# Two gated banded triangle-product layers over a pair tensor

A Trainium2 kernel in Tile, and a series of changes to it. Each change is traced through the code, then its result is given.

The kernel runs two layers over a pair tensor, each a group-norm affine, a per-pixel layer norm, gated left and right projections, a banded product over rows, an output norm and a gated output projection with a residual. The generator `layer` writes the work as numbered steps: a unit of eight columns from each half is loaded to a `zp` tile, scaled, measured by `inner_stats`, normalized, transposed to a `zT` tile and projected, while earlier chunks are mixed and output. Units 3, 5, 7, 9 and 11 have a second "left" unit beside them for the near-diagonal values. Sync moves data, tensor multiplies and transposes, scalar and vector drain PSUM, and gpsimd does part of the elementwise work. `InOrder` keeps the instructions that an engine gets through `en` in the order written, and Tile adds the semaphores and gives out the slots of each pool.

## The inputs

The reference program's inputs, by name, type and shape:

~~~text
x: float32 [1, 512, 512, 64]
L0_conv_src_mask: int32 [1, 512]
L0_conv_norm_scale: float32 [64]
L0_conv_norm_bias: float32 [64]
L0_conv_Wl: float32 [64, 128]
L0_conv_bl: float32 [128]
L0_conv_Wr: float32 [64, 128]
L0_conv_br: float32 [128]
L0_conv_Wlg: float32 [64, 128]
L0_conv_blg: float32 [128]
L0_conv_Wrg: float32 [64, 128]
L0_conv_brg: float32 [128]
L0_conv_Wog: float32 [64, 128]
L0_conv_bog: float32 [128]
L0_conv_out_norm_scale: float32 [128]
L0_conv_out_norm_bias: float32 [128]
L0_conv_Wo: float32 [128, 64]
L0_conv_bo: float32 [64]
L1_conv_src_mask: int32 [1, 512]
L1_conv_norm_scale: float32 [64]
L1_conv_norm_bias: float32 [64]
L1_conv_Wl: float32 [64, 128]
L1_conv_bl: float32 [128]
L1_conv_Wr: float32 [64, 128]
L1_conv_br: float32 [128]
L1_conv_Wlg: float32 [64, 128]
L1_conv_blg: float32 [128]
L1_conv_Wrg: float32 [64, 128]
L1_conv_brg: float32 [128]
L1_conv_Wog: float32 [64, 128]
L1_conv_bog: float32 [128]
L1_conv_out_norm_scale: float32 [128]
L1_conv_out_norm_bias: float32 [128]
L1_conv_Wo: float32 [128, 64]
L1_conv_bo: float32 [64]
~~~

## The kernel

This version passes the check below.

~~~python
from contextlib import ExitStack
import concourse.bass as bass
import concourse.tile as tile
from concourse import mybir
from concourse._compat import with_exitstack
from concourse.masks import make_identity
F32 = mybir.dt.float32
I32 = mybir.dt.int32
AF = mybir.ActivationFunctionType
ALU = mybir.AluOpType
AX = mybir.AxisListType
PSUM = bass.MemoryType.PSUM
DRAM = bass.MemoryType.DRAM
P = 128
WIN = 4
NEAR = 2 * WIN + 1
S = 64
JC = 128
JW = 16
JU = 8
JQ = 4
NU = JC // JU
HB = 8
HA = 16
NA = 3
NB = 32
GN_EPS = 1e-5
LN_EPS = 1e-6
_NAMES = [
    "src_mask", "norm_scale", "norm_bias", "Wl", "bl", "Wr", "br", "Wlg", "blg", "Wrg", "brg",
    "Wog", "bog", "out_norm_scale", "out_norm_bias", "Wo", "bo",
]
def col(v: bass.AP) -> bass.AP:
    return v.rearrange("(p o) -> p o", o=1)
def row(v: bass.AP) -> bass.AP:
    return v.rearrange("(o n) -> o n", o=1)
def mid(v: bass.AP, n: int) -> bass.AP:
    p, c = v.shape
    return v.unsqueeze(1).broadcast_to([p, n, c])
def last(v: bass.AP, n: int) -> bass.AP:
    p, c = v.shape
    return v.unsqueeze(2).broadcast_to([p, c, n])
class Block:
    def __init__(self, s: int, lo: int, hi: int):
        self.s, self.lo, self.hi, self.m = s, lo, hi, hi - lo
def row_blocks(n: int) -> list:
    step = S - 2 * WIN
    starts = list(range(0, n - S, step)) + [n - S]
    blocks, done = [], 0
    for s in starts:
        hi = S if s + S == n else S - WIN
        blocks.append(Block(s, done - s, hi))
        done = s + hi
    return sorted(blocks, key=lambda b: b.m)
@with_exitstack
def tile_two_banded_layers(
    ctx: ExitStack,
    tc: tile.TileContext,
    x: bass.AP,
    layers: list,
    out: bass.AP,
):
    nc = tc.nc
    _, L, _, D = x.shape
    H = layers[0]["Wl"].shape[1]
    x, out = x[0], out[0]
    G = D // 2
    blocks = row_blocks(L)
    LH = L // 2
    const = ctx.enter_context(tc.tile_pool(name="const", bufs=1))
    sm = ctx.enter_context(tc.tile_pool(name="sm", bufs=2))
    dram = ctx.enter_context(tc.tile_pool(name="dram", bufs=1, space=DRAM))
    ps2 = ctx.enter_context(tc.tile_pool(name="ps2", bufs=2, space=PSUM))
    first = ctx.enter_context(ExitStack())
    ps = first.enter_context(tc.tile_pool(name="ps", bufs=3, space=PSUM))
    psa = first.enter_context(tc.tile_pool(name="psa", bufs=1, space=PSUM))
    mid_x = dram.tile([L, L, D], F32, name="mid_x")
    slab = S * (S + 2 * WIN) * HA
    size = H // HA * slab
    left_of = dram.tile([len(blocks), size], F32, name="left_of")
    ident = const.tile([P, P], F32, name="ident")
    make_identity(nc, ident)
    all_ones = const.tile([P, P], F32, name="all_ones")
    nc.vector.memset(all_ones, 1.0)
    ones_row = const.tile([1, P], F32, name="ones_row")
    nc.vector.memset(ones_row, 1.0)
    same = const.tile([P, D], F32, name="same")
    nc.vector.tensor_tensor(same, ident[:, :D], ident[:, D:], ALU.add)
    pair = const.tile([P, G], F32, name="pair")
    nc.vector.tensor_reduce(pair, same.rearrange("p (g t) -> p g t", t=2), AX.X, ALU.add)
    nc.vector.tensor_scalar(
        same.rearrange("p (g t) -> p g t", t=2), last(pair, 2), 1.0 / (2.0 * L * L), None, ALU.mult
    )
    def one_bank():
        return ps.tile([P, 512], F32, tag="ps", name="bank")
    def two_banks():
        return ps2.tile([P, 1024], F32, tag="ps2", name="banks")
    def rsqrt(o: bass.AP, v: bass.AP, vec=nc.vector, e=nc.vector):
        p, n = v.shape
        t, u = (
            sm.tile([P, 3 * NB], F32, tag=f"rsqrt{i}", name="rsqrt", bufs=1)[:p, :n]
            for i in range(2)
        )
        vec.tensor_scalar(
            o.bitcast(I32), v.bitcast(I32), -0.5, float(0x5F3759DF), ALU.mult, ALU.add
        )
        e.tensor_tensor(t, o, o, ALU.mult)
        e.tensor_tensor(t, t, v, ALU.mult)
        e.tensor_scalar(u, t, -10.0 / 3.0, None, ALU.add)
        e.tensor_tensor(t, t, u, ALU.mult)
        e.tensor_scalar(t, t, 5.0, None, ALU.add)
        e.tensor_tensor(o, o, t, ALU.mult)
        e.tensor_tensor(t, o, o, ALU.mult)
        e.tensor_tensor(t, t, v, ALU.mult)
        e.tensor_scalar(t, t, -27.0 / 1024.0, 0.5625, ALU.mult, ALU.add)
        e.tensor_tensor(o, o, t, ALU.mult)
    PARTS = (
        ("right", 2 * H), ("left", 2 * H), ("gate", H), ("Wo", D), ("ob", 1), ("add", 2 * D),
        ("m", LH), ("m2", LH), ("near", NEAR * JQ),
    )
    n_pack = sum(n for _, n in PARTS)
    def views(pack: bass.AP) -> dict:
        r, at = {}, 0
        for nm, n in PARTS:
            r[nm] = pack[:, at : at + n]
            at += n
        return r
    def runs(n0: int, n1: int):
        n = n0
        while n < n1:
            r, k = divmod(n, NEAR)
            m = min(NEAR - k, n1 - n)
            yield n - n0, r, k, m
            n += m
    def strided(v: bass.AP, at: int, *dims) -> bass.AP:
        return bass.AP(tensor=v.tensor, offset=v.offset + at, ap=[list(d) for d in dims])
    def fetch_layer(i: int, w: dict, tmp) -> dict:
        def new(nm: str, shape: list, dt=F32):
            f[nm] = tmp.tile(shape, dt, name=f"{nm}_{i}")
            return f[nm]
        f = {}
        load = nc.scalar.dma_start
        new("raw", [P, 5 * H])
        new("ns", [P, 1])
        new("nb", [P, 1])
        for e in range(2):
            part = slice(e * D, (e + 1) * D)
            for n, nm in enumerate(("r", "rg", "l", "lg", "og")):
                load(f["raw"][part, n * H : (n + 1) * H], w[f"W{nm}"])
            load(f["ns"][part], col(w["norm_scale"]))
            load(f["nb"][part], col(w["norm_bias"]))
        new("brow", [1, 5 * H])
        for n, nm in enumerate(("r", "rg", "l", "lg", "og")):
            load(f["brow"][:, n * H : (n + 1) * H], row(w[f"b{nm}"]))
        load(new("osc", [H, 1]), col(w["out_norm_scale"]))
        load(new("obr", [H, 1]), col(w["out_norm_bias"]))
        load(new("wo", [H, D]), w["Wo"])
        load(new("bo", [1, D]), row(w["bo"]))
        load(new("mi", [1, L], I32), w["src_mask"])
        load(new("mq", [P, JQ], I32), w["src_mask"][0].rearrange("(q r) -> q r", r=JQ))
        nc.gpsimd.memset(new("ci", [P, JQ, NEAR], I32), 0)
        load(f["ci"][1 : P - 1], strided(w["src_mask"], JQ - WIN, (JQ, P - 2), (1, JQ), (1, NEAR)))
        m = w["src_mask"]
        for r in range(JQ):
            load(f["ci"][:1, r, WIN - r :], m[:, : NEAR - WIN + r])
            load(f["ci"][P - 1 :, r, : NEAR - 1 - r], m[:, L - NEAR + 1 + r :])
        return f
    def solve_layer(i: int, f: dict, r: dict, tmp, half: bass.AP):
        raw, brow = f["raw"], f["brow"]
        nc.vector.tensor_scalar(brow, brow, 1.0 / D, None, ALU.mult)
        hb = tmp.tile([P, P], F32, tag="hb", name=f"hb{i}")
        nc.vector.tensor_scalar(hb, half, f["nb"], None, ALU.mult)
        aug = tmp.tile([P, 5 * H], F32, tag="aug", name=f"aug{i}")
        nc.vector.tensor_scalar(aug, raw, f["ns"], None, ALU.mult)
        for nm, lo, hi in (("right", 0, 2), ("left", 2, 4), ("gate", 4, 5)):
            lo, hi = lo * H, hi * H
            pm = one_bank()[:, : hi - lo]
            nc.tensor.matmul(pm, lhsT=half, rhs=aug[:, lo:hi], start=True, stop=True)
            pb = one_bank()[:, : hi - lo]
            nc.tensor.matmul(pb, lhsT=hb, rhs=raw[:, lo:hi], start=True, stop=False)
            nc.tensor.matmul(pb, lhsT=ones_row, rhs=brow[:, lo:hi], start=False, stop=True)
            nc.vector.tensor_tensor(r[nm], aug[:, lo:hi], pm, ALU.subtract)
            nc.vector.tensor_tensor(r[nm], r[nm], pb, ALU.add)
        osc = f["osc"]
        tiny = tmp.tile([H, 1], F32, tag="tiny", name=f"tiny{i}")
        nc.vector.tensor_tensor(tiny, osc, osc, ALU.mult)
        nc.vector.tensor_scalar(tiny, tiny, 1e-37, None, ALU.is_lt)
        keep_os = tmp.tile([H, 1], F32, tag="keep_os", name=f"keep_os{i}")
        nc.vector.tensor_scalar(keep_os, tiny, -1.0, 1.0, ALU.mult, ALU.add)
        nc.vector.tensor_tensor(osc, osc, keep_os, ALU.mult)
        nc.vector.tensor_scalar(tiny, tiny, 1e-18, None, ALU.mult)
        nc.vector.tensor_tensor(osc, osc, tiny, ALU.add)
        inv = tmp.tile([H, 1], F32, tag="inv", name=f"inv{i}")
        nc.vector.reciprocal(inv, osc)
        nc.vector.tensor_tensor(r["ob"], f["obr"], inv, ALU.mult)
        nc.vector.tensor_scalar(r["Wo"], f["wo"], osc, None, ALU.mult)
        pb = one_bank()
        nc.tensor.matmul(pb[:, :D], lhsT=ones_row, rhs=f["bo"], start=True, stop=True)
        add = r["add"].rearrange("p (t c) -> p t c", c=D)
        nc.vector.tensor_copy(add[:, 0, :], pb[:, :D])
        mf = tmp.tile([1, L], F32, tag="mf", name=f"mf{i}")
        nc.vector.tensor_copy(mf, f["mi"])
        pm = one_bank()
        nc.tensor.matmul(pm[:, :L], lhsT=ones_row, rhs=mf, start=True, stop=True)
        for e in range(2):
            part = slice(e * S, (e + 1) * S)
            for o in range(2):
                to = r["m"][part].rearrange("p (c n o k) -> p o c n k", n=JC // 4, o=2, k=2)[:, o]
                of = pm[part, e * LH : (e + 1) * LH].rearrange(
                    "p (c n k o) -> p o c n k", n=JC // 4, o=2, k=2
                )[:, o]
                q = JW // 4
                nc.vector.tensor_copy(to[:, :, :q], of[:, :, JC // 4 - q :])
                nc.vector.tensor_copy(to[:, :, q:], of[:, :, : JC // 4 - q])
        nc.vector.tensor_tensor(r["m2"], r["m"], r["m"], ALU.mult)
        nc.vector.tensor_copy(r["near"].rearrange("p (r k) -> p r k", k=NEAR), f["ci"])
        mq = tmp.tile([P, JQ], F32, tag="mqf", name=f"mqf{i}")
        nc.vector.tensor_copy(mq, f["mq"])
        nc.vector.tensor_tensor(mq, mq, mq, ALU.mult)
        near = r["near"].rearrange("p (r k) -> p r k", k=NEAR)
        nc.vector.tensor_tensor(near, near, last(mq, NEAR), ALU.mult)
    def shifted(i: int, r: dict, tmp):
        add = r["add"].rearrange("p (t c) -> p t c", c=D)
        if i == 0:
            bias = tmp.tile([P, G], F32, name="bias")
            nc.vector.tensor_reduce(
                bias, add[:, 0, :].rearrange("p (g t) -> p g t", t=2), AX.X, ALU.add
            )
            nc.vector.scalar_tensor_tensor(bias, bias, 0.5, total, ALU.mult, ALU.add)
            spread(shift, bias)
        op = ALU.add if i else ALU.subtract
        nc.vector.tensor_tensor(add[:, 0, :], add[:, 0, :], shift, op)
        nc.vector.tensor_copy(add[:, 1, :], add[:, 0, :])
    def spread(o: bass.AP, v: bass.AP):
        nc.vector.tensor_copy(o.rearrange("p (g t) -> p g t", t=2), last(v, 2))
    ga = const.tile([P, D], F32, name="ga")
    gb = const.tile([P, D], F32, name="gb")
    shift = const.tile([P, D], F32, name="shift")
    total = const.tile([P, G], F32, name="total")
    fewer = const.tile([P, 2 * D], F32, name="fewer")
    def group_affine(mean: bass.AP, var: bass.AP, pool):
        ve = pool.tile([P, D], F32, name="g_ve")
        nc.vector.tensor_scalar(ve, var, GN_EPS, None, ALU.add)
        rsqrt(ga, ve)
        nc.vector.scalar_tensor_tensor(gb, mean, -1.0, ga, ALU.mult, ALU.mult)
    def input_stats():
        flat = x.rearrange("h w c -> (h w) c").rearrange("(p n) c -> p n c", p=P)
        per = L * L // P
        nt = min(128, per)
        n_t = per // nt
        with tc.tile_pool(name="gnx", bufs=3) as gx, tc.tile_pool(name="gns", bufs=1) as gs:
            st = gs.tile([P, G, n_t, 6], F32, name="gn_st")
            for t in range(n_t):
                xt = gx.tile([P, nt, D], F32, name="gn_x")
                nc.sync.dma_start(xt, flat[:, t * nt : (t + 1) * nt, :])
                for g in range(G):
                    nc.vector.bn_stats(st[:, g, t, :], xt[:, :, 2 * g : 2 * g + 2])
            mv = gs.tile([P, G, 2], F32, name="gn_mv")
            for g in range(G):
                nc.vector.bn_aggr(mv[:, g, :], st[:, g, :, :].rearrange("p t s -> p (t s)"))
            pm = one_bank()
            mean = gs.tile([P, G], F32, name="gn_mean")
            nc.vector.tensor_copy(mean, mv[:, :, 0])
            nc.tensor.matmul(pm[:, :G], lhsT=all_ones, rhs=mean, start=True, stop=True)
            tot = total
            nc.vector.tensor_scalar(tot, pm[:, :G], 1.0 / P, None, ALU.mult)
            dev = gs.tile([P, G], F32, name="gn_dev")
            nc.vector.tensor_tensor(dev, mean, tot, ALU.subtract)
            nc.vector.tensor_tensor(dev, dev, dev, ALU.mult)
            nc.vector.tensor_tensor(dev, dev, mv[:, :, 1], ALU.add)
            pv = one_bank()
            nc.tensor.matmul(pv[:, :G], lhsT=all_ones, rhs=dev, start=True, stop=True)
            var = gs.tile([P, G], F32, name="gn_var")
            nc.vector.tensor_scalar(var, pv[:, :G], 1.0 / P, None, ALU.mult)
            mc = gs.tile([P, D], F32, name="gn_mc")
            vc = gs.tile([P, D], F32, name="gn_vc")
            spread(mc, tot)
            spread(vc, var)
            group_affine(mc, vc, gs)
    pack = const.tile([P, n_pack], F32, name="pack")
    spare = dram.tile([P, n_pack], F32, name="spare")
    w = views(pack)
    class InOrder:
        def __init__(self, engine):
            self.engine = engine
        def __getattr__(self, name: str):
            f = getattr(self.engine, name)
            return lambda *a, **k: tc.keep_in_program_order(f(*a, **k))
    class en:
        tensor, vector, scalar, gpsimd, sync = map(
            InOrder, (nc.tensor, nc.vector, nc.scalar, nc.gpsimd, nc.sync)
        )
    zp = ctx.enter_context(tc.tile_pool(name="zp", bufs=12))
    class Unit:
        def __init__(self, at: int, blk: Block = None, j: int = 0, near: int = None):
            self.at, self.blk, self.j, self.near = at, blk, j, near
    def load(src: bass.AP, u: Unit):
        u.z = zp.tile([P, JU, D], F32, tag="z", name="z")
        if u.near is None:
            rows = slice(u.blk.s, u.blk.s + S)
            for e, j in enumerate((u.j, LH + u.j)):
                en.sync.dma_start(u.z[e * S : (e + 1) * S], src[rows, j : j + JU, :])
            return
        spans = [(0, u.near, u.near + JU)]
        if u.near + JU > NEAR * JQ:
            spans = [(o, u.near, u.near + JQ) for o in range(0, JU, JQ)]
        for o0, n0, n1 in spans:
            for o, r, k, m in runs(n0, n1):
                z = u.z[:, o0 + o : o0 + o + m, :].rearrange("q m c -> q (m c)")
                at, q0, q1 = r * (L + 1) + k - WIN, 0, P
                pieces = []
                if r == 0 and k < WIN:
                    q0, g = 1, min(m, WIN - k)
                    pieces = [(0, 0, g, 0), (0, g, m, at + g)]
                if r == JQ - 1 and k + m > WIN + 1:
                    q1, g = P - 1, max(0, WIN + 1 - k)
                    end = (P - 1) * JQ * (L + 1) + at
                    pieces = [(P - 1, 0, g, end), (P - 1, g, m, L * L - m)]
                en.sync.dma_start(
                    z[q0:q1],
                    strided(
                        src, (q0 * JQ * (L + 1) + at) * D, (JQ * (L + 1) * D, q1 - q0), (1, m * D)
                    ),
                )
                for q, g0, g1, a in pieces:
                    if g0 < g1:
                        en.sync.dma_start(
                            z[q : q + 1, g0 * D : g1 * D],
                            strided(src, a * D, (D, 1), (1, (g1 - g0) * D)),
                        )
    def affine(u: Unit, engine):
        engine.tensor_tensor(u.z, u.z, mid(ga, JU), ALU.mult)
        engine.tensor_tensor(u.z, u.z, mid(gb, JU), ALU.add)
    def inner_stats(u: Unit, st: bass.AP, k: int):
        en.vector.bn_stats(st[:, k, :], u.z[:, 2 * k : 2 * k + 2, :].rearrange("p t c -> p c t"))
    def inner_norm(u: Unit):
        z = u.z.rearrange("p (k t) c -> p k t c", t=2)
        m = u.mean.unsqueeze(3).broadcast_to([P, JU // 2, 2, D])
        en.gpsimd.tensor_tensor(z, z, m, ALU.subtract)
        en.gpsimd.tensor_tensor(u.z, u.z, last(u.rs, D), ALU.mult)
    def transposed(u: Unit):
        u.t = ztp.tile([P, JU // 2, P], F32, tag="zT", name="zT")
        pt = one_bank()
        for k in range(JU // 2):
            en.tensor.transpose(
                pt[:, k * P : (k + 1) * P],
                u.z[:, 2 * k : 2 * k + 2, :].rearrange("p j c -> p (j c)"), ident,
            )
        en.scalar.activation(u.t.rearrange("c k p -> c (k p)"), pt, AF.Identity, bias=1.0)
        if u.near is None:
            en.sync.dma_start(later[u.at], u.t)
    def place(k: int, e: int) -> int:
        return k // 2 * 4 + 2 * e + k % 2
    def projected(u: Unit, q: int, w: bass.AP):
        pr = two_banks().rearrange("p (e k h) -> p e k h", e=2, k=JQ // 2)
        for k in range(JQ // 2):
            for e in range(2):
                part = slice(e * D, (e + 1) * D)
                en.tensor.matmul(
                    pr[:, e, k, :], lhsT=u.t[part, q // 2 + k, :], rhs=w[part],
                    start=True, stop=True,
                )
        return pr
    def right(u: Unit, q: int, w: dict):
        pr = projected(u, q, w["right"]).rearrange("p e k h -> p (e k) h")
        sg = wk.tile([P, JQ, H], F32, tag="sg", name="sg", bufs=2)
        en.scalar.activation(sg, pr[:, :, H:], AF.Sigmoid)
        en.vector.tensor_tensor(
            RO[:, :, u.c + q : u.c + q + JQ, :],
            pr[:, :, :H].rearrange("p j (h t) -> p h j t", t=2),
            sg.rearrange("p j (h t) -> p h j t", t=2), ALU.mult,
        )
    def left(u: Unit, q: int, w: dict):
        n0 = u.near + q
        pr = projected(u, q, w["left"])
        sg = wk.tile([P, JQ, H], F32, tag="sg", name="sg", bufs=2)
        sl = sg.rearrange("p j h -> p (j h)").rearrange("p (s j x) -> p s j x", j=JQ, x=HA)
        sv = sl.rearrange("p s (k e) x -> p e k s x", e=2)
        for e in range(2):
            en.scalar.activation(
                sv[:, e], pr[:, e, :, H:].rearrange("p k (s x) -> p k s x", x=HA), AF.Sigmoid
            )
        near = w["near"][:, n0 : n0 + JQ].unsqueeze(1).unsqueeze(3)
        en.gpsimd.tensor_tensor(sl, sl, near.broadcast_to([P, H // HA, JQ, HA]), ALU.mult)
        for e in range(2):
            en.vector.tensor_tensor(
                sv[:, e], pr[:, e, :, :H].rearrange("p k (s x) -> p k s x", x=HA), sv[:, e],
                ALU.mult,
            )
        for o, r, k, m in runs(n0, n0 + JQ):
            for n, b in enumerate(blocks):
                q0 = b.s // JQ
                at = n * size + (r * (S + 2 * WIN + 1) + k) * HA
                en.sync.dma_start(
                    strided(
                        left_of, at, (JQ * (S + 2 * WIN + 1) * HA, S // JQ), (slab, H // HA),
                        (1, m * HA),
                    ),
                    sl[q0 : q0 + S // JQ, :, o : o + m, :].rearrange("q s j x -> q s (j x)"),
                )
    def take_left(n: int, h: int) -> bass.AP:
        A = lp.tile([P, S, HA], F32, tag="A", name="A")
        at = n * size + h * slab + WIN * HA
        for e in range(2):
            en.sync.dma_start(
                A[e * S : (e + 1) * S].rearrange("p i h -> p (i h)"),
                strided(left_of, at, ((S + 2 * WIN) * HA, S), (1, S * HA)),
            )
        return A
    def mix(c: int, A: bass.AP, h0: int, on_scalar: list):
        j0 = c % 2 * (JC - JW)
        R = RO[:, :, j0 : j0 + JC, :]
        pb = two_banks()
        ph = pb.rearrange("i (h j) -> i h j", j=JC)
        for turn in range(2):
            for h in range(HB // 2):
                for e in range(2):
                    part = slice(e * S, (e + 1) * S)
                    hh = (turn ^ e) * (HB // 2) + h
                    en.tensor.matmul(
                        ph[part, hh, :], lhsT=A[part, :, h0 % HA + hh],
                        rhs=R[part, (h0 + hh) // 2, :, hh % 2],
                        start=True, stop=True,
                    )
        q = HB // 4
        for n in range(2):
            o = R[:, h0 // 2 + n * q : h0 // 2 + (n + 1) * q]
            v = pb.rearrange("i (h t j) -> i h j t", t=2, j=JC)[:, n * q : (n + 1) * q]
            if on_scalar[n]:
                en.scalar.copy(o, v)
            else:
                en.vector.tensor_copy(o, v)
    class Out:
        def __init__(self, blk: Block, u: Unit, m: int):
            self.blk, self.at, self.j, self.c, self.m = blk, u.at, u.j, u.c, m
    def out_stats(o: Out, st: bass.AP, k: int):
        en.vector.bn_stats(
            st[:, k, :],
            RO[:, :, o.c + 2 * k : o.c + 2 * k + 2, :].rearrange("p h j t -> p h t j"),
        )
    def solve(w: dict, ins: list, outs: list, sti, sto):
        ni, no = len(ins) * JU, len(outs) * JU
        v = sm.tile([P, 3 * NB], F32, tag="var", name="var", bufs=1)[:, : ni + no]
        r = sm.tile([P, 3 * NB], F32, tag="rs", name="rs", bufs=3)[:, : ni + no]
        if ni:
            en.vector.tensor_scalar(
                v[:, :ni].rearrange("p (k t) -> p k t", t=2), sti[:, : ni // 2, 2::3],
                1.0 / D, LN_EPS, ALU.mult, ALU.add,
            )
            for n, u in enumerate(ins):
                u.rs = r[:, n * JU : (n + 1) * JU]
        if no:
            js = slice(outs[0].m, outs[0].m + no)
            vo = v[:, ni:]
            en.vector.scalar_tensor_tensor(
                vo.rearrange("p (k t) -> p k t", t=2), sto[:, :, 2::3], 1.0 / H,
                w["m2"][:, js].rearrange("p (k t) -> p k t", t=2), ALU.mult, ALU.mult,
            )
            en.vector.tensor_scalar(vo, vo, LN_EPS, None, ALU.add)
            nm = sm.tile([P, NB], F32, tag="nm", name="nm")[:, :no]
            en.vector.tensor_scalar(
                nm.rearrange("p (k t) -> p k t", t=2), sto[:, :, 1::3], -1.0, None, ALU.mult
            )
        rsqrt(r, v, en.vector, en.gpsimd)
        if no:
            ro = r[:, ni:]
            en.gpsimd.tensor_tensor(ro, ro, w["m"][:, js], ALU.mult)
            en.gpsimd.tensor_tensor(nm, nm, ro, ALU.mult)
            for n, o in enumerate(outs):
                o.rs, o.nm = ro[:, n * JU : (n + 1) * JU], nm[:, n * JU : (n + 1) * JU]
    def norm(o: Out):
        o.on = onp.tile([P, JU, H], F32, tag="on", name="on")
        for j in range(JU):
            en.scalar.activation(
                o.on[:, j, :].rearrange("p (h t) -> p h t", t=2), RO[:, :, o.c + j, :],
                AF.Identity, bias=o.nm[:, j : j + 1], scale=o.rs[:, j : j + 1],
            )
    def recall(o: Out):
        o.t = ztg.tile([P, JU // 2, P], F32, tag="zg", name="zg")
        en.sync.dma_start(o.t, later[o.at])
    def gates(o: Out, w: dict):
        b = o.blk
        o.g = []
        pgs = [
            one_bank()[:, : 2 * JQ * b.m].rearrange("h (k p) -> h k p", p=b.m) for e in range(2)
        ]
        for e, pg in enumerate(pgs):
            part = slice(e * D, (e + 1) * D)
            en.tensor.matmul(
                pg, lhsT=w["gate"][part],
                rhs=o.t[part].rearrange("c k (e p) -> c (k e) p", e=2)[:, :, b.lo : b.hi],
                start=True, stop=True,
            )
        for pg in pgs:
            g = gp.tile([H, 2 * JQ * (S - WIN)], F32, tag="gate", name="gate")
            g = g[:, : 2 * JQ * b.m].rearrange("h (k p) -> h k p", p=b.m)
            en.scalar.activation(g, pg, AF.Sigmoid)
            o.g.append(g)
    def turned(o: Out, w: dict):
        b = o.blk
        for e in range(2):
            pt = one_bank()
            for k in range(JQ):
                en.tensor.transpose(
                    pt[:, k * P : (k + 1) * P], o.on[:, place(k, e), :], ident
                )
            zh = ZH[(2 * o.n + e) % len(ZH)]
            en.vector.scalar_tensor_tensor(
                zh[:, :, : b.m], pt.rearrange("h (k p) -> h k p", p=S)[:, :, b.lo : b.hi], w["ob"], o.g[e],
                ALU.add, ALU.mult,
            )
    def rows_of(v: bass.AP, o: Out, e: int):
        b, j = o.blk, e * LH + o.j
        return v[b.s + b.lo : b.s + b.hi, j : j + JU, :].rearrange("p (k t) c -> p k (t c)", t=2)
    def fetch(src: bass.AP, o: Out, w: dict, n: int):
        o.n, o.xr = n, XR[n % len(XR)]
        for e in range(2):
            en.sync.dma_start(o.xr[e * S : e * S + o.blk.m, :, 1 : 1 + 2 * D], rows_of(src, o, e))
    def biased(o: Out, w: dict, stats: bool):
        n = S + o.blk.m
        f = o.xr[:n, :, 1 : 1 + 2 * D]
        add = fewer if stats and o.blk.m < S - WIN else w["add"]
        en.gpsimd.tensor_tensor(f, f, mid(add[:n], JU // 2), ALU.add)
    def end(dst: bass.AP, o: Out, w: dict):
        m = o.blk.m
        po = one_bank().rearrange("i (j c) -> i j c", c=D)
        for k in range(JQ):
            for e in range(2):
                for n in range(2):
                    en.tensor.matmul(
                        po[n * S : (n + 1) * S, 2 * k + e, :],
                        lhsT=ZH[(2 * o.n + e) % len(ZH)][:, 2 * k + n, :], rhs=w["Wo"],
                        start=True, stop=True,
                    )
        f = o.xr[: S + m, :, 1 : 1 + 2 * D]
        en.vector.tensor_tensor(
            f, po[: S + m].rearrange("i (k t) c -> i k (t c)", t=2), f, ALU.add
        )
        for e in range(2):
            en.sync.dma_start(rows_of(dst, o, e), o.xr[e * S : e * S + m, :, 1 : 1 + 2 * D])
    def sums(o: Out, first: bool, final: bool):
        n = S + o.blk.m
        for k in range(JU // 2):
            for t in range(2):
                en.tensor.matmul(
                    acc[t * D : (t + 1) * D], lhsT=o.xr[:n, k, 1 + t * D : 1 + (t + 1) * D],
                    rhs=o.xr[:n, k, t * (D + 1) : (t + 1) * (D + 1)],
                    start=first and k == 0, stop=final and k == JU // 2 - 1,
                )
    def layer(src: bass.AP, dst: bass.AP, w: dict, stats: bool, then=None):
        per = LH // JC
        n_chunks = len(blocks) * per
        LAG = NU + 14
        own = NU - JW // JU
        units, outs, lefts, mixes, looks, slabs = {}, {}, {}, {}, {}, {}
        free = NA * [NU - 2]
        for c in range(n_chunks):
            b, t0 = blocks[c // per], (c + 1) * NU
            for k in range(NU):
                t = c * NU + k
                units[t] = u = Unit(t, blk=b, j=c % per * JC + k * JU)
                j = k * JU if c % 2 == 0 else (JC + k * JU if k < own else JC - JW + (k - own) * JU)
                u.c = j
            for f in range(NU):
                o = outs[c * NU + LAG + f] = Out(
                    b, units[c * NU + (f + own) % NU], c % per * JC + f * JU
                )
                looks.setdefault(t0 + (8 + f if f > 3 else 10 + f // 2), []).append(o)
            step = [t0 + n for n, k in enumerate((2, 1, 2, 2, 1, 2, 1, 2, 2, 1)) for _ in range(k)]
            for n, t in enumerate(step):
                mixes.setdefault(t, []).append((c, n * HB))
            for h in range(H // HA):
                slabs.setdefault(free[-NA], []).append((c, h))
                free.append(step[(h + 1) * (HA // HB) - 1] + 1)
        for n in range(0, NEAR * JQ, JU):
            t = 3 + n // JU * 2
            lefts[t] = Unit(t, near=n)
        first_t, last_t = min(outs), max(outs)
        def inputs(t: int) -> list:
            return [d[t] for d in (units, lefts) if t in d]
        loads, affines, inners = {}, {}, {}
        count = [1, 1, 2, 1, 1, 1, 2, 1, 1, 1, 1, 0, 1, 1, 1, 0]
        ahead = {}
        done = -5 - NU
        for t in range(-7 - NU, n_chunks * NU):
            for _ in range(count[t % NU]):
                ahead[done + 7] = t
                done += 1
        for t in range(n_chunks * NU):
            for u in inputs(t):
                loads.setdefault(ahead[t] - 2, []).append(u)
                affines.setdefault(ahead[t], []).append(u)
                inners.setdefault(ahead[t] + 1, []).append((t, u))
        early = [u for t in sorted(loads) for u in loads[t] if u.near is None and u.at < 7]
        for u in early:
            load(src, u)
        yield
        A, sti, sto = {}, {}, None
        for t in range(min(loads), last_t + 3):
            if then and t == max(units) + 2:
                then()
            for u in loads.get(t, []):
                if u not in early:
                    load(src, u)
            if t + 2 in outs:
                recall(outs[t + 2])
            if t + 1 in outs:
                fetch(src, outs[t + 1], w, t + 1)
            for c, h in slabs.get(t, []):
                A[c, h] = take_left(c // per, h)
            for o in looks.get(t, []):
                if sto is None:
                    sto = sm.tile([P, NB // 2, 6], F32, tag="sto", name="sto"), []
                st, os = sto
                for k in range(JU // 2):
                    out_stats(o, st[:, len(os) * (JU // 2) :], k)
                os.append(o)
            for u in affines.get(t, []):
                affine(u, en.vector if u.at < NU + 4 else en.gpsimd)
            if t in outs:
                gates(outs[t], w)
            todo = []
            for at, u in inners.get(t, []):
                key = (at + 2) // 4
                if key not in sti:
                    sti[key] = sm.tile([P, 3 * NB // 4, 6], F32, tag="sti", name="sti", bufs=3), []
                st, us = sti[key]
                n = len(us) * (JU // 2)
                u.mean = st[:, n : n + JU // 2, 1::3]
                todo += [(u, st[:, n : n + JU // 2, :], k) for k in range(JU // 2)]
                us.append(u)
            for v in todo[: len(todo) // 2]:
                inner_stats(*v)
            if t in units:
                for q in range(0, JU, JQ):
                    right(units[t], q, w)
            if t in lefts:
                for q in range(0, min(JU, NEAR * JQ - lefts[t].near), JQ):
                    left(lefts[t], q, w)
            for u in inputs(t + 2):
                inner_norm(u)
            for u in inputs(t + 1):
                transposed(u)
            if t in outs:
                turned(outs[t], w)
                biased(outs[t], w, stats)
            for v in todo[len(todo) // 2 :]:
                inner_stats(*v)
            if t - 1 in outs:
                end(dst, outs[t - 1], w)
            if stats and t - 2 in outs:
                sums(outs[t - 2], t - 2 == first_t, t - 2 == last_t)
            if t % 4 == 3:
                st, us = sti.pop((t + 5) // 4, (None, []))
                so, os = sto or (None, [])
                sto = None
                if us or os:
                    solve(w, us, os, st, so)
            if t + 1 in outs:
                norm(outs[t + 1])
            for n, (c, h0) in enumerate(mixes.get(t, [])):
                mix(c, A[c, h0 // HA], h0, [True, n + 1 < len(mixes[t])])
    class Slices:
        def __init__(self, t: bass.AP):
            self.t, self.at = t.rearrange("p j h -> p (j h)"), 0
        def tile(self, shape: list, dtype, name: str, tag: str = None) -> bass.AP:
            n = shape[1] * (shape[2] if len(shape) > 2 else 1)
            v = self.t[:, self.at : self.at + n]
            self.at += n
            return v.rearrange("p (i c) -> p i c", i=shape[1]) if len(shape) > 2 else v
    def mid_stats(sm):
        sums = sm.tile([P, 2], F32, tag="t_sums", name="t_sums")
        sq = sm.tile([P, D], F32, tag="t_sq", name="t_sq")
        for t, at in enumerate((0, D)):
            part, c = slice(t * D, (t + 1) * D), slice(1 - t, 1 - t + D)
            nc.vector.tensor_copy(sums[part, 0:1], acc[part, at : at + 1])
            nc.vector.tensor_tensor(sq[part], acc[part, c], ident[part, part], ALU.mult)
        nc.vector.tensor_reduce(sums[:, 1:2], sq, AX.X, ALU.add)
        rhs = sm.tile([P, 2, D], F32, tag="t_rhs", name="t_rhs")
        for i in range(2):
            nc.vector.tensor_scalar(rhs[:, i, :], same, sums[:, i : i + 1], None, ALU.mult)
        pm = one_bank()[:, : 2 * D]
        nc.tensor.matmul(
            pm, lhsT=all_ones, rhs=rhs.rearrange("p i c -> p (i c)"), start=True, stop=True
        )
        ev = sm.tile([P, 2 * D], F32, tag="t_ev", name="t_ev")
        nc.vector.tensor_copy(ev, pm)
        var = sm.tile([P, D], F32, tag="t_var", name="t_var")
        nc.vector.tensor_tensor(var, ev[:, :D], ev[:, :D], ALU.mult)
        nc.vector.tensor_tensor(var, ev[:, D:], var, ALU.subtract)
        nc.vector.tensor_scalar(var, var, 0.0, None, ALU.max)
        group_affine(ev[:, :D], var, sm)
    two = layer(mid_x, out, w, False)
    one = layer(x, mid_x, w, True, lambda: next(two))
    with tc.tile_pool(name="setup", bufs=1) as tmp:
        half = tmp.tile([P, P], F32, name="half")
        nc.vector.memset(half, 0.0)
        for e in range(2):
            nc.vector.memset(half[e * D : (e + 1) * D, e * D : (e + 1) * D], 1.0 / D)
        nothing = tmp.tile([P, S * (S + 2 * WIN) // 2], F32, name="nothing")
        nc.gpsimd.memset(nothing, 0.0)
        got = [fetch_layer(i, v, tmp) for i, v in enumerate(layers)]
        later_pack = tmp.tile([P, n_pack], F32, name="later_pack")
        for i, (f, r) in enumerate(zip(got, (w, views(later_pack)))):
            solve_layer(i, f, r, tmp, half)
        input_stats()
        next(one)
        z = left_of.rearrange("b (p n) -> (b p) n", n=S * (S + 2 * WIN) // 2)
        for n in range(0, z.shape[0], P):
            nc.scalar.dma_start(z[n : n + P], nothing[: min(P, z.shape[0] - n)])
        for i, r in enumerate((w, views(later_pack))):
            shifted(i, r, tmp)
        nc.scalar.dma_start(spare, later_pack)
        nc.vector.tensor_copy(fewer, w["add"])
        for to, m in ((fewer, S - 2 * WIN), (w["add"], S - WIN)):
            for e in range(2):
                nc.scalar.dma_start(to[e * S + m : (e + 1) * S], nothing[: S - m, : 2 * D])
    keep = ctx.enter_context(tc.tile_pool(name="keep", bufs=1))
    RO = keep.tile([P, H // 2, 2 * JC - JW, 2], F32, name="RO")
    XR = [keep.tile([P, JU // 2, 2 * D + 2], F32, name=f"XR{i}") for i in range(4)]
    for t in XR:
        nc.vector.memset(t, 0.0)
        for at in (0, 2 * D + 1):
            nc.vector.memset(t[:, :, at : at + 1], 1.0)
    ZH = [keep.tile([H, 2 * JQ, S], F32, name=f"ZH{i}") for i in range(4)]
    for t in ZH:
        nc.gpsimd.memset(t, 0.0)
    acc = psa.tile([P, 512], F32, name="acc")[:, : D + 1]
    later = dram.tile([len(blocks) * LH // JU, P, JU // 2, P], F32, name="later")
    ztp = ctx.enter_context(tc.tile_pool(name="ztp", bufs=2))
    ztg = ctx.enter_context(tc.tile_pool(name="ztg", bufs=2))
    lp = ctx.enter_context(tc.tile_pool(name="lp", bufs=NA))
    wk = ctx.enter_context(tc.tile_pool(name="wk", bufs=3))
    onp = ctx.enter_context(tc.tile_pool(name="onp", bufs=1))
    gp = ctx.enter_context(tc.tile_pool(name="gp", bufs=2))
    next(one, None)
    nc.sync.dma_start(pack, spare)
    mid_stats(Slices(onp.tile([P, JU, H], F32, tag="on", name="on")))
    first.close()
    ps = ctx.enter_context(tc.tile_pool(name="ps_all", bufs=4, space=PSUM))
    next(two, None)
_INS = ["x"] + [f"L{i}_conv_{n}" for i in range(2) for n in _NAMES]
def build(arrays):
    import concourse.bacc as _bacc
    nc = _bacc.Bacc("TRN2", target_bir_lowering=False, num_devices=1)
    aps = {}
    for name in _INS:
        a = arrays[f"in_{name}_dram"]
        aps[name] = nc.dram_tensor(
            f"in_{name}_dram", a.shape, mybir.dt.from_np(a.dtype), kind="ExternalInput"
        ).ap()
    out = nc.dram_tensor("out_0_dram", aps["x"].shape, F32, kind="ExternalOutput").ap()
    layers = [{n: aps[f"L{i}_conv_{n}"] for n in _NAMES} for i in range(2)]
    with tile.TileContext(nc) as tc:
        tile_two_banded_layers(tc, aps["x"], layers, out)
    return nc
def kernel(**inputs):
    import numpy as _np
    from concourse.bass_utils import run_bass_kernel_spmd as _run
    arrays = {f"in_{n}_dram": _np.ascontiguousarray(inputs[n]) for n in _INS}
    nc = build(arrays)
    r = _run(nc, [arrays], core_ids=[0])
    return r.results[0]["out_0_dram"]
~~~

## The check

Each version is built for the chip and then run in the instruction-level simulator with its race detector on. The run must end, and the outputs must be finite and agree with the reference within bounds. A version can fail by a data race (a PSUM bank conflict among them), a semaphore race, a deadlock, NaN or inf, wrong values, a read of memory that it has not written, or a refusal by the build. The simulator fills memory that was never written with NaN and refuses most reads of bytes that still belong to an earlier tile. Tile gives a tile its slot at its first write; tiles of one tag take their slots in the order in which the code first writes them, while other ready work may be reordered; a deadlock over slots is found when the kernel is built.

## Change 1, to the kernel above

~~~diff
--- before.py
+++ after.py
@@ -579,11 +579,11 @@
         def inputs(t: int) -> list:
             return [d[t] for d in (units, lefts) if t in d]
         loads, affines, inners = {}, {}, {}
-        count = [1, 1, 2, 1, 1, 1, 2, 1, 1, 1, 1, 0, 1, 1, 1, 0]
+        count = [1, 1, 2, 1, 2, 1, 1, 2, 1, 1, 1, 0, 1, 1, 0, 0]
         ahead = {}
-        done = -5 - NU
+        done = -4 - NU
         for t in range(-7 - NU, n_chunks * NU):
-            for _ in range(count[t % NU]):
+            for _ in range(1 if 0 <= t < NU else count[t % NU]):
                 ahead[done + 7] = t
                 done += 1
         for t in range(n_chunks * NU):
@@ -595,7 +595,7 @@
         for u in early:
             load(src, u)
         yield
-        A, sti, sto = {}, {}, None
+        A, sti, sto, then_affine = {}, {}, None, []
         for t in range(min(loads), last_t + 3):
             if then and t == max(units) + 2:
                 then()
~~~

The change rewrites the `count` table and the starting `done`, and uses one unit per step throughout the first `NU` steps. Two things are to be checked: whether every unit's `inner_stats` comes no later than the `solve` that pops its `sti` key, and whether the twelve `zp` slots serve every `load` with no wait on work queued behind it.

`solve` at step t pops key `(t + 5) // 4`, and a unit's key is `(at + 2) // 4`. Units 4k-2 to 4k+1 therefore need `inner_stats`, issued at `ahead + 1`, by step 4k-5; unit 4k+1 is tightest and needs a lead of 7. The table still sums to 16. Units 0 to 6 get steps -9, -9, -8, -7, -6, -4, -3, steps 0 to 15 give unit t + 7 step t, and later leads run from 7 to 10. No lead is under 7, and within a step `inner_stats` precedes `solve`.

A slot is freed by the unit's transposes in step at - 1. At lead 10 the load stands in step at - 12, one after the transposes of unit at - 12. Left units tighten this: loads 13 to 19 stand in steps 0, 0, 1, 2, 2, 3, 4, and their slots are freed in steps -1, 0, 1, 2, 2, 3, 4. The `zT` and `sg` slots needed before those transposes wait on sync only for copies of earlier steps, so each wait ends.

Verdict: it passes the check.

Result: the version passed the check.

## Change 2, to the kernel above

~~~diff
--- before.py
+++ after.py
@@ -595,7 +595,7 @@
         for u in early:
             load(src, u)
         yield
-        A, sti, sto = {}, {}, None
+        A, sti, sto, then_affine = {}, {}, None, []
         for t in range(min(loads), last_t + 3):
             if then and t == max(units) + 2:
                 then()
@@ -615,8 +615,10 @@
                 for k in range(JU // 2):
                     out_stats(o, st[:, len(os) * (JU // 2) :], k)
                 os.append(o)
-            for u in affines.get(t, []):
+            for u in affines.pop(t, []):
                 affine(u, en.vector if u.at < NU + 4 else en.gpsimd)
+            if t % 4 == 3 and t > NU:
+                then_affine = affines.pop(t + 1, [])
             if t in outs:
                 gates(outs[t], w)
             todo = []
@@ -654,6 +656,9 @@
                 st, us = sti.pop((t + 5) // 4, (None, []))
                 so, os = sto or (None, [])
                 sto = None
+                for u in then_affine:
+                    affine(u, en.gpsimd)
+                then_affine = []
                 if us or os:
                     solve(w, us, os, st, so)
             if t + 1 in outs:
~~~

After step `NU`, every fourth step takes the next step's `affines` early and runs them on `en.gpsimd` just before `solve`. Two things are to be checked: whether each unit gets `affine` exactly once, after its `load` and before its `inner_stats`, and whether the gpsimd work queued behind the moved `affine` is not needed to free that unit's `zp` slot.

Each unit enters `affines` once, under `ahead[t]`, and both readers use `pop`, so a unit taken early is gone when its own step comes. `t % 4 == 3 and t > NU` first holds at step 19, where unit 28, with `ahead` 20, is taken. Its `load` stands in step 18, the moved `affine` at the end of step 19 and its `inner_stats` in step 21. The loop over `then_affine` stands under the same `t % 4 == 3`, so no unit is left over. All moved units are numbered above `NU + 4`, so gpsimd was their engine already.

Leads in this table are 7 to 9, so a load stands in step at - 11 or later. The last left unit is transposed in step 10, so the twelve slots then turn over by unit: the slot comes from unit at - 12, with `inner_norm` in step at - 14 and transposes in step at - 13. The moved `affine` stands in step at - 10 or later, after both. The `solve` work queued behind it frees nothing that this load needs.

Verdict: it passes the check.

Result: the version passed the check.

## Change 3, on top of change 2

~~~diff
--- before.py
+++ after.py
@@ -588,7 +588,7 @@
                 done += 1
         for t in range(n_chunks * NU):
             for u in inputs(t):
-                loads.setdefault(ahead[t] - 2, []).append(u)
+                loads.setdefault(ahead[t] - (3 if ahead[t] % 4 == 0 else 2), []).append(u)
                 affines.setdefault(ahead[t], []).append(u)
                 inners.setdefault(ahead[t] + 1, []).append((t, u))
         early = [u for t in sorted(loads) for u in loads[t] if u.near is None and u.at < 7]
@@ -658,7 +658,7 @@
                 sto = None
                 for u in then_affine:
                     affine(u, en.gpsimd)
-                then_affine = []
+                then_affine.clear()
                 if us or os:
                     solve(w, us, os, st, so)
             if t + 1 in outs:
~~~

The change issues `load` one step earlier for units whose `ahead` step is a multiple of four, and empties `then_affine` in place. Two things are to be checked: whether every earlier `load` gets one of the twelve `zp` slots without waiting on work queued behind it, and whether the list that `clear()` empties has no later reader.

`ahead` is 3 for unit 11 and its left unit and 4 for unit 12, so all three loads now stand in step 1, unit 12 last. Before it come units 0 to 11 and lefts 3, 5, 7, 9 and 11, 17 loads. With twelve slots it needs six tiles freed: units 0 to 3, left 3 and unit 4, whose transposes are in step 3.

`InOrder` holds sync at this load, so `en.sync.dma_start(later[u.at], u.t)` of unit 2, written later in step 1, cannot issue. The two `ztp` slots come to be held by units 2 and 3, and unit 2's needs that copy. The activation of left 3 gets no `zT` slot, so `left` in step 3 has no `u.t`. Unit 4's transposes stand behind `left` on tensor, no `zp` slot comes free, and the load never issues.

The list emptied by `clear()` came out of `affines` by `pop`, and `loads` and `inners` have lists of their own, so nothing reads it later. The circle over slots remains.

Verdict: it deadlocks.

Result: the version deadlocked.

~~~text
DeadlockException: Deadlock detected!
Tile zT_1278 (needed by I-1284, InstActivation from kernel.py::288) is waiting for a slot of tag 'zT' (without tag= or offset=, a tile's tag is its name) of pool 'ztp' (bufs=2); all of that tag's slots are held by zT_1232, zT_1270.
Tile z_1203 (needed by I-1204, InstDMACopy from kernel.py::288) is waiting for a slot of tag 'z' (without tag= or offset=, a tile's tag is its name) of pool 'zp' (bufs=12); all of that tag's slots are held by z_1067, z_1096, z_1099, z_1122, z_1156, z_1159, z_1162, z_1195, z_1198, z_949, z_952, z_955.
If the tiles on a line above must be live at the same time, raise bufs= for their tag or give some of them another tag.
  line 766, in kernel: nc = build(arrays)
  line 759, in build: with tile.TileContext(nc) as tc:
~~~

## Change 4, to the kernel above

~~~diff
--- before.py
+++ after.py
@@ -529,7 +529,7 @@
                 for n in range(2):
                     en.tensor.matmul(
                         po[n * S : (n + 1) * S, 2 * k + e, :],
-                        lhsT=ZH[(2 * o.n + e) % len(ZH)][:, 2 * k + n, :], rhs=w["Wo"],
+                        lhsT=ZH[(2 * o.n + n) % len(ZH)][:, e * JQ + k, :], rhs=w["Wo"],
                         start=True, stop=True,
                     )
         f = o.xr[: S + m, :, 1 : 1 + 2 * D]
~~~

In `end`, the stationary operand now picks its `ZH` tile by `n` and its slice by `e * JQ + k`. Two things are to be checked: whether that tile and slice hold the column and row half which `turned` wrote for the `po` position being filled, and whether `po` lines up with the rows and columns `fetch` put in `o.xr`.

`right` stores column q + 2k + e at position q + 2e + k, and `place(k, e)` undoes that, so `turned` transposes column 2k + e into block k. The split `"h (k p) -> h k p", p=S` turns block k into slices 2k and 2k + 1, one per column half. Tile `ZH[(2 * o.n + e) % len(ZH)]` thus holds column 2k + e of half n at slice 2k + n. That is what `po[n * S : (n + 1) * S, 2 * k + e, :]` needs.

The new operand takes tile n, slice 4e + k, which is column 2(2e + k // 2) + n of half k % 2. For n = 0, e = 0, k = 1 this is column 0 of the second half where column 2 of the first belongs. Of the 16 triples (n, e, k), only (0, 0, 0) and (1, 1, 3) agree.

`fetch` puts half e at partition `e * S` with columns as `(k t)`, and `po` is read as `"i (k t) c -> i k (t c)"`, so the residual lines up. Fourteen of sixteen products are added to the wrong pixels.

Verdict: it gives wrong values.

Result: the version gave wrong values.

~~~text
output 0 (1, 512, 512, 64): relative error 2.923e-01 (under 2e-2 is asked for); farthest at (0, 396, 245, 45): 0.0039827823638916016 for 1.7892215251922607
~~~

## Change 5, on top of change 2

~~~diff
--- before.py
+++ after.py
@@ -615,10 +615,14 @@
                 for k in range(JU // 2):
                     out_stats(o, st[:, len(os) * (JU // 2) :], k)
                 os.append(o)
-            for u in affines.pop(t, []):
-                affine(u, en.vector if u.at < NU + 4 else en.gpsimd)
-            if t % 4 == 3 and t > NU:
-                then_affine = affines.pop(t + 1, [])
+            for v in (t, t + 1) if t % 4 == 3 else (t,):
+                for u in affines.pop(v, []):
+                    if u.at < NU + 4:
+                        affine(u, en.vector)
+                    elif v == t:
+                        affine(u, en.gpsimd)
+                    else:
+                        then_affine.append(u)
             if t in outs:
                 gates(outs[t], w)
             todo = []
~~~

Every fourth step, the first `NU` included, now handles the next step's `affines` too, early units at once on `en.vector` and others through `then_affine`. Two things are to be checked: whether each unit gets `affine` once between `load` and `inner_stats`, and whether no early `affine` on `en.vector` awaits a `zp` slot whose release needs vector work queued behind it.

Both steps' entries leave by `affines.pop(v, [])`, so each unit is handled once. A unit taken early is scaled at `ahead - 1`, between its `load` at `ahead - 2` or earlier and its `inner_stats` at `ahead + 1`. For unit 12, with `ahead` 4, these are steps 3, 2 and 5, so the first place holds.

Unit 12 is the 18th load, after units 0 to 11 and five left units. With twelve `zp` slots it needs six tiles freed, the sixth by unit 4's transposes in step 3. In step 3 its `affine` stands on vector ahead of the multiplies of `right(units[t], q, w)` for unit 3. On tensor, that `right` takes both `ps2` slots, one per `q`, and each is freed by its vector multiply. `left` of step 3 then asks for a third, and unit 4's transposes stand behind it.

The circle closes: `affine` waits for the load, the load for unit 4's transposes, these for the matmuls of `left`, those for a `ps2` slot, and that slot for a multiply queued behind `affine`. `InOrder` lets none of them pass.

Verdict: it deadlocks.

Result: the version deadlocked.

~~~text
DeadlockException: Deadlock detected!
Tile z_1241 (needed by I-1242, InstDMACopy from kernel.py::288) is waiting for a slot of tag 'z' (without tag= or offset=, a tile's tag is its name) of pool 'zp' (bufs=12); all of that tag's slots are held by z_1067, z_1104, z_1107, z_1122, z_1160, z_1163, z_1166, z_1195, z_1198, z_949, z_952, z_955.
Tile banks_1319 (needed by I-1320, InstMatmult from kernel.py::288) is waiting for a slot of tag 'ps2' of pool 'ps2' (bufs=2); all of that tag's slots are held by banks_1303, banks_1311.
If the tiles on a line above must be live at the same time, raise bufs= for their tag or give some of them another tag.
  line 770, in kernel: nc = build(arrays)
  line 763, in build: with tile.TileContext(nc) as tc:
~~~
